# A change to a kernel

A Trainium2 kernel in raw Bass. Each change is traced through the code before it is run; then its result is given, and at the end why.

## The inputs

From the reference program:

~~~python
kernel_name = 'mk_perceiver_d4_seqx_r4_4fa2cb'
~~~

The reference program's inputs, by name, type and shape:

~~~text
x: float32 [2, 256, 256]
ctx_1024: float32 [2, 4096, 256]
mask_BxS2_ik0: int32 [2, 4096]
L0_xattn_q_w: float32 [256, 256]
L0_xattn_q_b: float32 [256]
L0_xattn_k_w: float32 [256, 256]
L0_xattn_k_b: float32 [256]
L0_xattn_v_w: float32 [256, 256]
L0_xattn_v_b: float32 [256]
L0_attn_w_down_q: float32 [128, 256]
L0_attn_w_down_kv: float32 [128, 256]
L0_attn_w_up_q: float32 [1024, 128]
L0_attn_w_up_k: float32 [1024, 128]
L0_attn_w_up_v: float32 [1024, 128]
L0_attn_w_out: float32 [256, 1024]
L0_attn_ln_scale: float32 [256]
L0_attn_ln_bias: float32 [256]
L0_ffn_w1: float32 [1024, 256]
L0_ffn_conv_w: float32 [1024, 1, 3]
L0_ffn_conv_b: float32 [1024]
L0_ffn_w2: float32 [256, 1024]
L1_xattn_Wq: float32 [256, 256]
L1_xattn_Wk: float32 [256, 256]
L1_xattn_Wv: float32 [256, 256]
L1_xattn_Wo: float32 [256, 256]
L1_attn_Wq: float32 [256, 256]
L1_attn_Wk: float32 [256, 256]
L1_attn_Wv: float32 [256, 256]
L1_attn_Wu: float32 [256, 256]
L1_attn_bu: float32 [256]
L1_ffn_gate_w: float32 [256, 16]
L1_ffn_gate_b: float32 [16]
L1_ffn_shared_wg: float32 [256, 128]
L1_ffn_shared_wu: float32 [256, 128]
L1_ffn_shared_wd: float32 [128, 256]
L1_ffn_experts_wg: float32 [16, 256, 128]
L1_ffn_experts_wu: float32 [16, 256, 128]
L1_ffn_experts_wd: float32 [16, 128, 256]
L2_attn_norm_w: float32 [256]
L2_attn_Wq: float32 [256, 1024]
L2_attn_Wkv: float32 [256, 2048]
L2_attn_Wout: float32 [1024, 256]
L2_attn_Wg: float32 [256, 16]
L2_ffn_W_r: float32 [256, 256]
L2_ffn_W_k: float32 [256, 256]
L2_ffn_W_v: float32 [256, 256]
L2_ffn_mu_r: float32 [256]
L2_ffn_mu_k: float32 [256]
L3_xattn_Wq: float32 [256, 256]
L3_xattn_Wk: float32 [256, 256]
L3_xattn_Wv: float32 [256, 256]
L3_xattn_Wp: float32 [256, 256]
L3_xattn_focusing_factor: float32 []
L3_attn_Wqkv: float32 [256, 768]
L3_attn_bqkv: float32 [768]
L3_attn_Wout: float32 [256, 256]
L3_attn_bout: float32 [256]
L3_ffn_wqkv: float32 [2, 256, 1536]
L3_ffn_q_scale: float32 [2, 64]
L3_ffn_k_scale: float32 [2, 64]
L3_ffn_wo: float32 [2, 512, 256]
L3_ffn_ln_g: float32 [2, 256]
L3_ffn_ln_b: float32 [2, 256]
L3_ffn_w1: float32 [2, 256, 1364]
L3_ffn_b1: float32 [2, 1364]
L3_ffn_w2: float32 [2, 682, 256]
L3_ffn_b2: float32 [2, 256]
~~~

## The kernel

This version passes the check below. Parts that the changes do not touch are left out, as marked.

~~~python
from contextlib import ExitStack
import numpy as np
import concourse.bass as bass
from concourse import mybir
F = mybir.dt.float32
R32 = mybir.dt.float32r
BF = mybir.dt.bfloat16
I32 = mybir.dt.int32
ALU = mybir.AluOpType
ACT = mybir.ActivationFunctionType
AX = mybir.AxisListType.X
BIG = float(2.0 ** 100)
# ... lines 13 to 18 stand in the diff
        self.serial = False
    def wait(self, *tokens):
        if self.serial and self.n > self.seen.get(id(self), 0):
            self.eng.wait_ge(self.sem, self.n)
            self.seen[id(self)] = self.n
        for t in tokens:
            if t is None:
                continue
            if isinstance(t, list):
                self.wait(*t)
                continue
            sem, key, value = t
            if self.seen.get(key, 0) < value:
                self.eng.wait_ge(sem, value)
                self.seen[key] = value
    def done(self, ins):
        self.n += 1
        ins.then_inc(self.sem, 1)
        return (self.sem, id(self), self.n)
    def last(self):
        return (self.sem, id(self), self.n) if self.n else None
class Queue:
    def __init__(self, engine, sems):
        self.engine, self.sems, self.count, self.i = engine, sems, [0] * len(sems), 0
    def go(self, out, src, *waits):
        i = self.i
        self.i = (i + 1) % len(self.sems)
        if self.count[i]:
            self.engine.wait((self.sems[i], (id(self), i), self.count[i]))
        self.engine.wait(*waits)
        self.count[i] += 16
        self.engine.eng.dma_start(out, src).then_inc(self.sems[i], 16)
        return (self.sems[i], (id(self), i), self.count[i])
class Slot:
    def __init__(self, ap):
        self.ap, self.free = ap, []
class Ring:
    def __init__(self, aps):
        self.slots, self.i = [Slot(a) for a in aps], 0
    def take(self):
        s = self.slots[self.i]
        self.i = (self.i + 1) % len(self.slots)
        return s
def build(nc, D, out, stage=12):
    ctx = ExitStack()
    with ctx:
        def sb(name, shape, dt=F):
            return ctx.enter_context(nc.sbuf_tensor(name, shape, dt))
        def sem(name):
            return ctx.enter_context(nc.semaphore(name))
        PE = Engine(nc.tensor, sem("s_pe"))
        DV = Engine(nc.vector, sem("s_dve"))
        AC = Engine(nc.scalar, sem("s_act"))
        PO = Engine(nc.gpsimd, sem("s_pool"))
        SP = Engine(nc.sync, sem("s_sp"))
        PO.serial = True
        Q = Queue(SP, [sem(f"s_d{i}") for i in range(100)])
        def now():
            return [PE.last(), DV.last(), AC.last(), PO.last()]
        def mm(o, l, r, *w, start=True, stop=True, inc=None, cols=False):
            PE.wait(*w)
            i = nc.tensor.matmul(o, l, r, start=start, stop=stop, skip_group_check=cols)
            return PE.done(i) if (stop if inc is None else inc) else None
        def tr(o, x, ident, *w):
            PE.wait(*w)
            return PE.done(nc.tensor.transpose(o, x, ident))
        def act(o, x, f, *w, **k):
            AC.wait(*w)
            return AC.done(nc.scalar.activation(o, x, f, **k))
        def ts(o, x, a, b, op0, op1, *w, E=DV, **k):
            E.wait(*w)
            if b is None:
                return E.done(E.eng.tensor_scalar(o, x, a, None, op0, **k))
            return E.done(E.eng.tensor_scalar(o, x, a, b, op0, op1, **k))
        def tt(o, x, y, op, *w, E=DV):
            E.wait(*w)
            return E.done(E.eng.tensor_tensor(o, x, y, op))
        def stt(o, x, s, y, op0, op1, *w, **k):
            DV.wait(*w)
            return DV.done(nc.vector.scalar_tensor_tensor(out=o, in0=x, scalar=s, in1=y, op0=op0, op1=op1, **k))
        def red(o, x, op, *w, **k):
            DV.wait(*w)
            return DV.done(nc.vector.tensor_reduce(o, x, AX, op, **k))
        def cp(o, x, *w, E=DV):
            E.wait(*w)
            if E is AC:
                return E.done(nc.scalar.activation(o, x, ACT.Copy))
            if E is PO:
                return E.done(nc.gpsimd.tensor_scalar(o, x, 1.0, None, ALU.mult))
            return E.done(E.eng.tensor_copy(o, x))
        def rec(o, x, *w):
            DV.wait(*w)
            return DV.done(nc.vector.reciprocal(o, x))
        def fill(o, v, *w, E=PO):
            E.wait(*w)
            return E.done(E.eng.memset(o, v))
        def rsqrt(o, x, c, op, *w):
            a = ts(o, x, c, None, op, None, *w)
            a = act(o, o, ACT.Sqrt, a)
            return rec(o, o, a)
        X = sb("X", [128, NT, 256])
        XN = sb("XN", [128, NT, 256])
# ... lines 121 to 127 stand in the diff
        sel = sb("sel", [128, 17])
        hm8 = sb("hm8", [128, 8])
        bmask = sb("bmask", [128, 2, 256])
        onesf = sb("onesf", [128, 128])
        XR0 = sb("XR0", [128, 1])
        st = sb("st", [128, NT, 6])
        mv = sb("mv", [128, NT, 2])
        rs = sb("rs", [128, NT])
        sm = sb("sm", [128, 256])
        PS = ctx.enter_context(nc.psum_tensor("PS", [128, 8, 512], F))
        banks = Ring([PS[:, i, :] for i in range(8)])
# ... lines 139 to 145 left out
        def wload(t, at, name, kt, n, *w, rows=None):
            v = wview(t, at, kt * n, (kt, n))
            src = D[name] if rows is None else rows
# ... lines 149 to 159 left out
        PE.wait(*cst)
        def layernorm(src, eps, *w, dst=None, E2=PO):
            dst = XN if dst is None else dst
# ... lines 163 to 172 left out
        def turn(src, toks, dst, evac=None, n=2, *w):
# ... lines 174 to 190 left out
        def tokp(lhs, kt, t, Wt, c0, n, toks, bank=None, at=0):
# ... lines 192 to 196 left out
        def selfattn(units, P, Pn, PT, rsum):
# ... lines 198 to 201 left out
            def first(i):
                u = units[i]
                b = banks.take()
                for q in range(2):
                    o = b.ap[:, q * 256:(q + 1) * 256]
                    s = True
                    if u["mask"] is not None:
                        mm(o, idb[:, :], msk[:, u["mask"], q * 256:(q + 1) * 256], b.free, start=True, stop=False)
                        s = False
                    k = mm(o, u["q"][:, q * 128:(q + 1) * 128], u["k"], u["w"], b.free, start=s, stop=True)
                j = i % 4
                nm = rsum[:, j * 8:j * 8 + 2]
                m = red(nm, b.ap.rearrange("p (a b) -> p a b", a=2), ALU.max, k, u_free.get(j), negate=True)
                p = ringP.take()
                ss = rsum[:, j * 8 + 2:j * 8 + 4]
                for q in range(2):
                    e = act(p.ap[:, q * 256:(q + 1) * 256], b.ap[:, q * 256:(q + 1) * 256], ACT.Exp, m, p.free,
                            bias=nm[:, q:q + 1], scale=1.0, accum_out=ss[:, q:q + 1])
                b.free = [e, m]
                r = rec(rsum[:, j * 8 + 4:j * 8 + 6], ss, e)
                rr = rsum[:, j * 8 + 4:j * 8 + 6]
                if u["gate"] is not None:
                    r = tt(rr, rr, u["gate"], ALU.mult, r)
# ... lines 225 to 231 stand in the diff
            def second(i):
                pn, z = S1.pop(i)
                b = banks.take()
                for k in range(2):
                    for q in range(2):
                        t = tr(b.ap[:, k * 256 + q * 128:k * 256 + (q + 1) * 128],
                               pn.ap[:, q * 256 + k * 128:q * 256 + (k + 1) * 128], idf[:, :], z, b.free)
                pn.free = [t]
                pt = ringT.take()
                c = cp(pt.ap, b.ap, t, pt.free, E=(DV, AC)[i % 2])
                b.free = [c]
                S2[i] = (pt, c)
            def third(i):
                pt, c = S2.pop(i)
                pt.free = [units[i]["pv"](pt.ap, c)]
# ... lines 247 to 254 left out
        def add_out(src, kt, Wt, toks, extra=None, dst=None):
            dst = X if dst is None else dst
# ... lines 257 to 273 left out
        m1 = ts(mrow[0:64, 128:256], mf[0:64, :], -BIG, None, ALU.mult, None, m1a)
# ... lines 275 to 281 left out
        b.free = [e]
# ... lines 283 to 287 left out
        b.free = [t_any]
        def load_l0x(*w):
# ... lines 290 to 293 left out
            return dict(q=q[0], k=k[0], v=v[0], tok=[q[1], k[1], v[1]] + c, qb=sm[:, 0:2], kb=sm[:, 2:4])
        def load_l1x(*w):
            r = {}
            tok = []
            for i, n in enumerate("qkvo"):
# ... lines 299 to 301 left out
            return r
        def crossattn(W, lay, xn_tok):
            start = now() + [xn_tok]
            o = 0
            def part(n, dt=F):
                nonlocal o
# ... lines 308 to 335 stand in the diff
                    e = ts(q32[:, m, :], b.ap, W["qb"][:, m:m + 1], 0.25, ALU.add, ALU.mult, k, W["tok"])
                else:
                    for bb in range(2):
                        e = ts(q32[:, m, bb * 256:(bb + 1) * 256], b.ap[:, bb * 256:(bb + 1) * 256],
                               anyk[:, bb:bb + 1], 0.25, ALU.mult, ALU.mult, k, t_any)
                b.free = [e]
                h = cp(qp[0][:, m, :], q32[:, m, :], e)
                r = tt(qr[:, m, :], q32[:, m, :], qp[0][:, m, :], ALU.subtract, h)
                l = cp(qp[1][:, m, :], qr[:, m, :], r)
                l2 = tt(qp[2][:, m, :], qr[:, m, :], qp[1][:, m, :], ALU.subtract, l)
# ... lines 346 to 571 stand in the diff
        def load_l0a(*w):
            r, tok = {}, []
            at = 0
            for n, kt, m in (("dq", 2, 128), ("dkv", 2, 128), ("uq", 1, 1024), ("uqs", 1, 1024), ("uk", 1, 1024),
                             ("uks", 1, 1024), ("uv", 1, 1024), ("o", 8, 256), ("C", 1, 512), ("S", 1, 512)):
                r[n], t = wload(WB, at, "L0a_" + n, kt, m, *w)
                at += kt * m
# ... lines 579 to 585 left out
        tvb = Q.go(vbt, D["L0x_vb"].rearrange("(a n) -> a n", a=1).to_broadcast([128, 256]))
        if "fake0" in D:
            e = Q.go(X[:, :, :], D["fake0"].rearrange("(t p) n -> p t n", p=128), now(), ht)
            cp(XR0[:, :], X[:, 0, 0:1], e)
# ... lines 590 to 607 left out
        def heads64(k2, base):
            QZ = wview(WK, 0, 8192, (16, 512))
            return QZ
        QZ = wview(WK, 0, 8192, (16, 512))
# ... lines 612 to 619 left out
        XR = wview(WK, 30208, 1024, (4, 256))
# ... lines 621 to 629 left out
        W = WL0a
# ... lines 631 to 634 left out
        ht = turn(XR, ln2, HT, affine(g_, b_, W["tok"]))
# ... lines 636 to 641 left out
        def rope(n, ns, src, m, dsts, sc):
# ... lines 643 to 645 left out
            e1 = stt(u.ap, b.ap, sc, W["C"][:, 0, :], ALU.mult, ALU.mult, k, u.free, W["tok"])
            e2 = stt(v.ap, b2.ap, sc, W["S"][:, 0, :], ALU.mult, ALU.mult, k2, v.free)
# ... lines 648 to 656 left out
        def vproj(lhs, kt, Wv, c0, toks, dst=None, n=1024):
# ... lines 658 to 666 left out
        def attn64(nh, wts, mask, gate=None, gtok=None, OTv=None):
            OTv = OT if OTv is None else OTv
            units, held = [], {}
            for bb in range(2):
                for h in range(nh):
                    def pv(PTap, c, bb=bb, h=h):
# ... lines 673 to 702 left out
        XQ = wview(WK, 5120, 1024, (4, 256))
# ... lines 704 to 742 left out
        ht = turn(XQ, xq, HT)
# ... lines 744 to 799 left out
        ht = turn(XN, ln, HT)
        W = WL1x
# ... lines 802 to 830 left out
        ht = turn(XN, ln, HT)
# ... lines 832 to 835 left out
        def attn16(Wq, Wk, Wv, toks, sc, mask, qb=None, kb=None, vb=None):
# ... lines 837 to 888 left out
        W = WL1a
        PO.wait(*s3)
        AC.wait(*s3)
# ... lines 892 to 904 left out
        AC.wait(*s4)
        PO.wait(*s4)
        ln = layernorm(X, 1e-5, s4)
        ht = turn(XN, ln, HT)
# ... lines 909 to 974 left out
        ht = turn(XN, ln, HT)
        S = [wview(WK, 4096 * i, 4096) for i in range(4)]
        CT = Ring([wview(WK, 16384 + 1024 * i, 1024, (2, 512)) for i in range(3)])
        CN = Ring([wview(WK, 19456 + 2048 * i, 2048, (8, 256)) for i in range(3)])
        PT4 = Ring([wview(WK, 25600 + 512 * i, 512) for i in range(4)])
        mxs = wview(WK, 27648, 64)
        for bb in range(2):
# ... lines 982 to 1004 left out
            pend = []
            def pvx(item):
                cn, ld, j0, pts = item
# ... lines 1008 to 1017 left out
            for g in range(8):
                if g % 2 == 0:
                    cn = CN.take()
                    r0 = bb * 4096 + g * 512
                    ld = Q.go(cn.ap, D["ctx"][r0:r0 + 1024, :].rearrange("(t p) n -> p t n", p=128), s5, cn.free)
# ... lines 1023 to 1060 left out
        W = WL2a
# ... lines 1062 to 1074 left out
        ht = turn(XR, xr, HT, scaled)
# ... lines 1076 to 1109 left out
        W = WL2f
        ln = layernorm(X, 1e-5, s7)
        ht = turn(XN, ln, HT)
# ... lines 1113 to 1117 left out
        for f in range(2):
# ... lines 1119 to 1121 left out
            e2 = cp(dv[:, :, 0:1], hv[:, :, 0:1], ht)
# ... lines 1123 to 1143 left out
        s8 = now()
# ... lines 1145 to 1161 left out
        WL3a = load_l3a(s8)
        for e_ in (DV, AC, PO):
            e_.wait(*s8)
        W = WL3x
        ln = layernorm(X, 1e-5, s8)
        ht = turn(XN, ln, HT)
        NB = 4
        o_ = 0
        def part(n):
            nonlocal o_
            v = WK[:, o_:o_ + n]
            o_ += n
            return v
        CT = Ring([part(1024).rearrange("p (a b) -> p a b", a=2) for _ in range(3)])
        AXR = Ring([part(NB * 256).rearrange("p (a b) -> p a b", a=NB) for _ in range(2)])
        NPR = Ring([part(NB * 304).rearrange("p (a h c) -> p a h c", a=NB, h=16) for _ in range(2)])
        RPR = Ring([part(NB * 304).rearrange("p (a h c) -> p a h c", a=NB, h=16) for _ in range(2)])
# ... lines 1179 to 1185 stand in the diff
        GTs = part(1024).rearrange("p (b f c) -> p b f c", b=2, f=2)
        KV = part(2 * 2 * 272).rearrange("p (b c n) -> p b c n", b=2, c=2)
        YY = part(1024).rearrange("p (a b) -> p a b", a=4)
        YYT = part(1024).rearrange("p (a b) -> p a b", a=2)
        epsc = part(1)
# ... lines 1191 to 1197 stand in the diff
        for s in CNR.slots:
            pad.append(fill(s.ap[:, :, 256:257], 1.0, s8))
        focR = Ring([PS[:, i, :] for i in range(4)])
        GB = [Slot(PS[:, 4 + i, :]) for i in range(2)]
        for s in focR.slots + GB:
# ... lines 1203 to 1208 stand in the diff
                if i % 2 == 0:
                    b = focR.take()
                lhs, lt = lhs_of(i)
# ... lines 1212 to 1271 stand in the diff
                n = g * NB + i
                for c in range(2):
                    x = mm(GB[c].ap[:, 0:257], kh.ap[:, i, c * 128:(c + 1) * 128], cn.ap[:, i, 0:257], toks[i], ld,
                           GB[c].free, start=n == 0, stop=n == 31, inc=True)
            kh.free = [x]
            cn.free = [x]
            if g == 7:
                for c in range(2):
# ... lines 1280 to 1301 stand in the diff
        yv_ = []
        for bb in range(2):
            gt = []
            for f in range(2):
                b = banks.take()
                for c in range(2):
                    k = tr(b.ap[:, c * 128:(c + 1) * 128], GS[:, bb, c, f * 128:(f + 1) * 128], idf[:, :], gts, b.free)
                e = cp(GTs[:, bb, f, :], b.ap[:, 0:256], k)
# ... lines 1310 to 1312 left out
            for c in range(2):
                b = banks.take()
                for f in range(2):
                    x = mm(b.ap[:, 0:256], GTs[:, bb, f, c * 128:(c + 1) * 128], W["v"][:, f, :], gt, b.free,
                           start=f == 0, stop=f == 1)
                e = stt(KV[:, bb, c, 0:256], b.ap[:, 0:256], 1.0 / 256, bmask[:, c, :], ALU.mult, ALU.mult, x)
                b.free = [e]
                e2 = ts(KV[:, bb, c, 256:272], hm16[:, c, :], GS[:, bb, c, 256:257], 1.0 / 4096, ALU.mult, ALU.mult, t_hm, gts)
# ... lines 1321 to 1350 left out
        W = WL3a
        ln = layernorm(X, 1e-5, s9)
        ht = turn(XN, ln, HT)
# ... lines 1354 to 1362 left out
        XL = XN
# ... lines 1364 to 1372 left out
        XS = wview(WK, 30208, 1024, (4, 256))
        OT3 = wview(WK, 16384, 2048, (4, 512))
        for l in range(2):
            W = WL3f
            sl = now()
            for e_ in (DV, AC, PO):
                e_.wait(*sl)
# ... lines 1380 to 1389 left out
            def shifted(f, src, dst, k):
                if f == 0:
                    return cp(dst, src, k)
                sv = src.rearrange("p (b t) -> p b t", b=2)
                dv = dst.rearrange("p (b t) -> p b t", b=2)
                return cp(dv[:, :, 1:256], sv[:, :, 0:255], k, zz)
            ht = turn(XL, [xtok] * NT, HT, shifted)
            fin = []
            for which in range(2):
# ... lines 1399 to 1401 left out
                for t in range(NT):
# ... lines 1403 to 1414 left out
                    C = tab[:, t, 0:64] if which == 0 else tab[:, t, 128:192]
# ... lines 1416 to 1419 left out
                    e2 = tt(s3[:, :, 0:32], q3[:, :, 32:64], Sb[:, :, 0:32].to_broadcast([128, 8, 32]), ALU.mult, e, s.free, ttab, E=PO)
                    e2 = tt(s3[:, :, 32:64], q3[:, :, 0:32], Sb[:, :, 32:64].to_broadcast([128, 8, 32]), ALU.mult, e, E=PO)
# ... lines 1422 to 1425 left out
                for m in range(4):
# ... lines 1427 to 1429 left out
                    if which == 0:
                        e = cp(QZ[0:64, 2 * m, :], b.ap[0:64, :], k, zh, E=DV)
                        e2 = cp(QZ[64:128, 2 * m + 1, :], b.ap[64:128, :], k, zh, E=AC)
# ... lines 1433 to 1450 left out
            ht = turn(XS, ln, HT, affine(sm[:, 76:78], sm[:, 78:80], small))
            if l == 0:
                sw = now()
# ... lines 1454 to 1473 left out
            if l == 0:
                sw = now()
# ... lines 1476 to 1482 left out
def host_arrays(v):
# ... lines 1484 to 1495 left out
    ctx = C(v["ctx_1024"]).reshape(8192, 256)
# ... lines 1497 to 1516 left out
    ct = np.repeat(cos.T, 2, axis=0)
# ... lines 1518 to 1583 left out
    ms = [np.where(m, -BIG, 0.0).astype(f).reshape(2, 128, 256).transpose(1, 0, 2).reshape(128, 512) for m in ms]
# ... lines 1585 to 1591 left out
    A["c_hm16"] = hm
    A["c_bmask"] = np.ascontiguousarray(np.repeat(hm, 16, axis=1))
    lo = (np.arange(16)[None, :] < np.arange(16)[:, None]).astype(f)
    A["c_lower"] = np.ascontiguousarray(np.broadcast_to(lo.reshape(1, 256), (128, 256)))
    return A
def program(nc, arrays, stage=12):
# ... lines 1598 to 1603 stand in the diff
    import concourse.bacc as _bacc
    from concourse.bass_utils import run_bass_kernel_spmd as _run
    arrays = host_arrays(inputs)
    nc = _bacc.Bacc("TRN2", target_bir_lowering=False, num_devices=1)
    program(nc, arrays)
    r = _run(nc, [{"in_" + n: a for n, a in arrays.items()}], core_ids=[0])
    return np.asarray(r.results[0]["out_0"]).reshape(2, 256, 256)
~~~

## The check

Each version is built for the chip and then run in the instruction-level simulator with its race detector on. The run must end, and the outputs must be finite and agree with the reference within bounds. A version can fail by a data race, a semaphore race, a deadlock, NaN or inf, wrong values, a read of memory that it has not written, or a refusal by the build. The simulator fills memory that was never written with NaN and refuses most reads of bytes that still belong to an earlier tile.

## Change 1, to the kernel above

~~~diff
--- before.py
+++ after.py
@@ -13,6 +13,7 @@
 MAGIC = 12582912.0
 NT = 4
 HID = 682
+WKN = 34432
 class Engine:
     def __init__(self, eng, sem):
         self.eng, self.sem, self.n, self.seen = eng, sem, 0, {}
@@ -121,7 +122,7 @@
         HT = sb("HT", [128, 2, 512])
         WA = sb("WA", [128, 4096])
         WB = sb("WB", [128, 8704])
-        WK = sb("WK", [128, 33792])
+        WK = sb("WK", [128, WKN])
         idf = sb("idf", [128, 128])
         idb = sb("idb", [128, 128], BF)
         msk = sb("msk", [128, 3, 512], BF)
@@ -225,7 +226,7 @@
                 pn = ringN.take()
                 for q in range(2):
                     z = ts(pn.ap[:, q * 256:(q + 1) * 256], p.ap[:, q * 256:(q + 1) * 256], rr[:, q:q + 1], None,
-                           ALU.mult, None, r, pn.free, E=PO)
+                           ALU.mult, None, r, pn.free)
                 p.free = [z]
                 u_free[j] = z
                 S1[i] = (pn, z)
@@ -308,28 +309,28 @@
                 v = WK[:, o:o + n]
                 o += n
                 return v if dt is F else v.bitcast(dt)
-            KS = [part(2048, BF) for _ in range(3)]
+            KS = [part(2048, BF) for _ in range(4)]
             KH, KM, KL = part(2048, BF), part(2048, BF), part(2048, BF)
             CT = Ring([part(1024).rearrange("p (a b) -> p a b", a=2) for _ in range(2)])
             K32 = Ring([part(512) for _ in range(2)])
             V = [part(4832).rearrange("p (a b) -> p a b", a=32) for _ in range(2)]
-            PR = Ring([part(1024) for _ in range(3)])
+            PR = Ring([part(512) for _ in range(5)])
             QS = part(4096, BF).rearrange("p (h t) -> p h t", h=16)
-            PV = Ring([part(256) for _ in range(2)])
+            PV = Ring([part(256) for _ in range(1)])
             mx = part(64)
-            mxb = part(32, BF)
+            mxb = part(16, BF)
             mxr = part(16)
-            rd = part(16)
-            assert o <= 33792, o
-            ones16 = bmask
-            q32 = V[1][:, :, :].rearrange("p a b -> p (a b)")[:, 0:1024].rearrange("p (a b) -> p a b", a=2)
+            rd = Ring([part(36) for _ in range(2)])
+            assert o <= WKN, o
             qx = V[1][:, :, :].rearrange("p a b -> p (a b)")
+            q32 = qx[:, 0:1024].rearrange("p (a b) -> p a b", a=2)
             qp = [qx[:, 1024 + 512 * i:1536 + 512 * i].bitcast(BF).rearrange("p (a b) -> p a b", a=2) for i in range(3)]
             qr = qx[:, 2560:3584].rearrange("p (a b) -> p a b", a=2)
             qt = []
             DV.wait(*start)
             PO.wait(*start)
             AC.wait(*start)
+            PE.wait(*start)
             for m in range(2):
                 b, k = feat(W["q"], m * 128, 128, HT, 2, [xn_tok, W["tok"]])
                 if lay == 0:
@@ -346,226 +347,241 @@
                 qt += [h, l, l2]
             z1 = fill(QS[96:100, :, :], 1.0, start, E=DV)
             z2 = fill(QS[96:99, :, :], 0.0, z1, E=DV)
-            qsd = {}
-            for hh in range(16):
-                m, r0 = hh // 8, (hh % 8) * 16
-                for j, s in enumerate((0, 1, 2, 0, 1, 0)):
-                    qsd.setdefault(hh, []).append(
-                        Q.go(QS[16 * j:16 * j + 16, hh, :], qp[s][r0:r0 + 16, m, :], qt, start))
-            qdone = [x for v in qsd.values() for x in v]
-            ko = (0, 0, 0, 1, 1, 2)
-            kparts = (KH, KM, KL)
-            kst = []
-            for s in range(3):
-                kst.append(fill(KS[s][96:99, :], 1.0, start, E=PO))
+            free0 = now()
+            kst = [fill(KS[s][96:99, :], 1.0, E=PO) for s in range(4)]
+            sq_ = D["scrq"]
+            qw = [Q.go(sq_[s].rearrange("(m p) t -> p m t", p=128), qp[s], qt, start) for s in range(3)]
+            qd = [Q.go(QS[16 * j:16 * j + 16, :, :], sq_[s].rearrange("(h p) t -> p h t", p=16), qw[s], start)
+                  for j, s in enumerate((0, 1, 2, 0, 1, 0))]
             vc = []
             for s in range(2):
                 vv = V[s]
-                w = qdone if s == 1 else None
-                vc.append([fill(vv[:, :, 136:151], 0.0, start, w, E=PO),
-                           fill(vv[:, :, 0:136].rearrange("p a (h c) -> p a h c", c=17)[:, :, :, 16], 1.0, start, w, E=PO)])
-            kpar_free = [[], ]
-            state = dict(kfree=[], vfree=[[], []], ktok={}, vtok={}, kstfree=[[], [], []], stk={})
-            pj = [Slot(PS[:, 7, :])]
-            pj[0].free = start
-            P1 = Ring([PS[:, 4, :], PS[:, 5, :]])
-            ST = Ring([PS[:, 0:2, :], PS[:, 2:4, :]])
-            PVB = Slot(PS[:, 6, :])
-            for s in P1.slots + ST.slots + [PVB]:
-                s.free = start
+                vc.append(None)
+            def vconst(s, *w):
+                vv = V[s]
+                vc[s] = [fill(vv[:, :, 136:151], 0.0, *w, E=PO),
+                         fill(vv[:, :, 0:136].rearrange("p a (h c) -> p a h c", c=17)[:, :, :, 16], 1.0, *w, E=PO)]
+            vconst(0)
+            ko = (0, 0, 0, 1, 1, 2)
+            kparts = (KH, KM, KL)
+            kfree, vfree = [], [[], []]
+            ktok, vtok, stk, mtok = {}, {}, {}, {}
+            kstfree, mxfree = [[] for _ in range(4)], [[], []]
+            PJ = Ring([PS[:, 6, :], PS[:, 7, :]])
+            P1 = Ring([PS[:, 3, :], PS[:, 4, :]])
+            ST = Ring([PS[:, 0, :], PS[:, 1, :], PS[:, 2, :]])
+            PVB = Slot(PS[:, 5, :])
+            for s in PJ.slots + P1.slots + ST.slots + [PVB]:
+                s.free = free0
             cT = D["ctxT"]
-            def project(g, c):
-                bb, m = g // 2, g % 2
+            def chunk(g, c):
                 ct = CT.take()
+                bb = g // 2
                 src = cT[:, bb * 4096 + c * 512:bb * 4096 + (c + 1) * 512].rearrange("(t p) n -> p t n", p=128)
-                ld = Q.go(ct.ap, src, start, ct.free)
-                b = pj[0]
+                return ct, Q.go(ct.ap, src, start, ct.free)
+            def keys(g, c, ct, ld):
+                m = g % 2
+                b = PJ.take()
                 for k in range(2):
                     x = mm(b.ap, W["k"][:, k, m * 128:(m + 1) * 128], ct.ap[:, k, :], ld, b.free, W["tok"],
                            start=k == 0, stop=k == 1)
+                    if k == 0:
+                        yield
                 k32 = K32.take()
+                sl = slice(c * 512, (c + 1) * 512)
                 if lay == 0:
                     e = act(k32.ap, b.ap, ACT.Identity, x, k32.free, bias=W["kb"][:, m:m + 1], scale=1.0)
+                    h = act(KH[:, sl], b.ap, ACT.Identity, kfree, bias=W["kb"][:, m:m + 1], scale=1.0)
                 else:
                     e = act(k32.ap, b.ap, ACT.Copy, x, k32.free)
+                    h = act(KH[:, sl], b.ap, ACT.Copy, kfree)
+                b.free = [h]
+                ct.free = ct.free + [x]
+                r = tt(k32.ap, k32.ap, KH[:, sl], ALU.subtract, e, h, E=PO)
+                m1 = cp(KM[:, sl], k32.ap, r, kfree, E=DV)
+                l = tt(KL[:, sl], k32.ap, KM[:, sl], ALU.subtract, m1, kfree, E=PO)
+                k32.free = [l]
+                ktok.setdefault(g, []).append(l)
+                yield
+            def values(g, c, ct, ld):
+                m = g % 2
+                b = PJ.take()
+                for t in range(4):
+                    for k in range(2):
+                        x = mm(b.ap[:, t * 128:(t + 1) * 128], ct.ap[:, k, t * 128:(t + 1) * 128],
+                               W["v"][:, k, m * 128:(m + 1) * 128], ld, b.free, W["tok"], start=k == 0, stop=k == 1)
+                    if t < 3:
+                        yield
+                dst = V[g % 2][:, c * 4:c * 4 + 4, 0:136].rearrange("p a (h c) -> p a h c", c=17)[:, :, :, 0:16]
+                e = cp(dst, b.ap.rearrange("p (a h c) -> p a h c", a=4, h=8), x, vfree[g % 2], vc[g % 2], E=AC)
                 b.free = [e]
-                sl = slice(c * 512, (c + 1) * 512)
-                wf = state["kfree"]
-                h = cp(KH[:, sl], k32.ap, e, wf, E=PO)
-                r = tt(k32.ap, k32.ap, KH[:, sl], ALU.subtract, h, E=PO)
-                m1 = cp(KM[:, sl], k32.ap, r, E=PO)
-                l = tt(KL[:, sl], k32.ap, KM[:, sl], ALU.subtract, m1, E=PO)
-                k32.free = [l]
-                state["ktok"].setdefault(g, []).append(l)
+                ct.free = ct.free + [x]
+                vtok.setdefault(g, []).append(e)
                 yield
-                vv = V[g % 2]
-                for hf in range(2):
-                    b = pj[0]
-                    for q in range(2):
-                        t = hf * 2 + q
-                        for k in range(2):
-                            x = mm(b.ap[:, q * 128:(q + 1) * 128], ct.ap[:, k, t * 128:(t + 1) * 128],
-                                   W["v"][:, k, m * 128:(m + 1) * 128], b.free, start=k == 0, stop=k == 1)
-                    dst = vv[:, c * 4 + hf * 2:c * 4 + hf * 2 + 2, 0:136].rearrange("p a (h c) -> p a h c", c=17)
-                    for q in range(2):
-                        e = cp(dst[:, q, :, 0:16], b.ap[:, q * 128:(q + 1) * 128].rearrange("p (h c) -> p h c", c=16),
-                               x, state["vfree"][g % 2], vc[g % 2], E=AC)
-                    b.free = [e]
-                    state["vtok"].setdefault(g, []).append(e)
-                    ct.free = [x]
-                    yield
+            def allof(g, what):
+                for c in range(8):
+                    ct, ld = chunk(g, c)
+                    ct.free = []
+                    yield from what(g, c, ct, ld)
             def stack(s):
                 g, hh = s // 8, s % 8
-                ks = KS[s % 3]
-                tk = state["ktok"][g]
+                ks = KS[s % 4]
                 d = []
                 for j, pn in enumerate(ko):
-                    d.append(Q.go(ks[16 * j:16 * j + 16, :], kparts[pn][16 * hh:16 * hh + 16, :], tk,
-                                  state["kstfree"][s % 3], kst[s % 3]))
+                    d.append(Q.go(ks[16 * j:16 * j + 16, :], kparts[pn][16 * hh:16 * hh + 16, :], ktok[g],
+                                  kstfree[s % 4], kst[s % 4]))
                 d.append(Q.go(ks[99:100, :], scr[lay:lay + 1, (g // 2) * 4096:(g // 2) * 4096 + 4096], md[lay],
-                              state["kstfree"][s % 3]))
-                state["stk"][s] = d
+                              kstfree[s % 4]))
+                stk[s] = d
                 if hh == 7:
-                    state["kfree"] = d
-            state["mtok"] = {}
-            mxfree = [[], []]
-            def pass1_steps(s):
+                    kfree[:] = d
+            def where(s):
                 g, hh = s // 8, s % 8
-                bb, h = g // 2, (g % 2) * 8 + hh
-                ks = KS[s % 3]
+                return g, hh, g // 2, (g % 2) * 8 + hh
+            state = {}
+            def rowmax(s):
+                g, hh, bb, h = where(s)
+                ks = KS[s % 4]
                 mt = mx[:, (s % 2) * 32:(s % 2) * 32 + 32]
-                tk = []
                 for q in range(2):
                     for c in range(8):
                         b = P1.take()
                         x = mm(b.ap, QS[0:100, h, bb * 256 + q * 128:bb * 256 + (q + 1) * 128],
-                               ks[0:100, c * 512:(c + 1) * 512], state["stk"][s], qsd[h], z2, b.free)
+                               ks[0:100, c * 512:(c + 1) * 512], stk[s], qd, z2, b.free)
                         e = red(mt[:, q * 8 + c:q * 8 + c + 1], b.ap, ALU.max, x, mxfree[s % 2])
                         b.free = [e]
-                        tk.append(e)
-                        yield
+                        if q * 8 + c < 15:
+                            yield
                 state["p1"] = x
                 nm = mxr[:, (s % 2) * 8:(s % 2) * 8 + 2]
                 r1 = mxr[:, (s % 2) * 8 + 2:(s % 2) * 8 + 4]
                 nb = mxb[:, (s % 2) * 8:(s % 2) * 8 + 8].rearrange("p (q c) -> p q c", c=4)
-                a = red(nm, mt[:, 0:16].rearrange("p (a b) -> p a b", a=2), ALU.max, tk[-1], mxfree[s % 2], negate=True)
+                a = red(nm, mt[:, 0:16].rearrange("p (a b) -> p a b", a=2), ALU.max, e, mxfree[s % 2], negate=True)
                 h1 = cp(nb[:, :, 0], nm, a)
                 r = tt(r1, nm, nb[:, :, 0], ALU.subtract, h1)
                 h2 = cp(nb[:, :, 1], r1, r)
                 h3 = tt(nb[:, :, 2], r1, nb[:, :, 1], ALU.subtract, h2)
-                state["mtok"][s] = (nb, [h1, h2, h3])
+                mtok[s] = (nb, [h1, h2, h3])
+                yield
             def maxrow(s):
-                g, hh = s // 8, s % 8
-                bb, h = g // 2, (g % 2) * 8 + hh
-                nb, w = state["mtok"][s]
-                b = pj[0]
+                g, hh, bb, h = where(s)
+                nb, w = mtok[s]
+                b = PJ.take()
                 bv = b.ap.bitcast(BF)
                 for q in range(2):
                     PE.wait(w, b.free)
                     x = PE.done(nc.tensor.transpose(bv[96:99, q * 128:(q + 1) * 128], nb[:, q, 0:3], idb[:, :]))
-                e = cp(QS[96:99, h, bb * 256:bb * 256 + 256], bv[96:99, 0:256], x, state["p1x"])
+                e = cp(QS[96:99, h, bb * 256:bb * 256 + 256], bv[96:99, 0:256], x, state["p1"])
                 b.free = [e]
                 mxfree[s % 2] = [x]
                 state["mrow"] = e
-            def finish(s):
-                g, hh = s // 8, s % 8
-                bb, h = g // 2, (g % 2) * 8 + hh
-                pv = PV.take()
-                e = cp(pv.ap, PVB.ap[:, 0:256], state["pvt"], pv.free)
-                PVB.free = [e]
-                b = pj[0]
+            def finish(s, part):
+                g, hh, bb, h = where(s)
+                if part == 0:
+                    pv = PV.take()
+                    e = cp(pv.ap, PVB.ap[:, 0:256], state["pvt"], pv.free)
+                    PVB.free = [e]
+                    state["pvs"] = (pv, e)
+                    return
+                pv, e = state["pvs"]
+                b = PJ.take()
                 for q in range(2):
-                    x = mm(b.ap[:, q * 17:q * 17 + 17], pv.ap[:, q * 128:(q + 1) * 128], sel[:, :], e, b.free)
+                    x = tr(b.ap[:, q * 128:(q + 1) * 128], pv.ap[:, q * 128:(q + 1) * 128], idf[:, :], e, b.free)
                 pv.free = [x]
-                r = rec(rd[:, 0:2], b.ap[:, 0:34].rearrange("p (a b) -> p a b", a=2)[:, :, 16], x, state.get("rdfree"))
+                r_ = rd.take()
+                sm_ = r_.ap[:, 0:34].rearrange("p (a b) -> p a b", a=2)
+                e = red(sm_, b.ap[:, 0:256].rearrange("p (a j c) -> p a c j", a=2, j=4)[:, :, 0:17, :], ALU.add, x, r_.free)
+                b.free = [e]
+                r = rec(r_.ap[:, 34:36], sm_[:, :, 16], e)
                 for q in range(2):
                     t = 2 * bb + q
                     if lay == 0:
-                        e = stt(X[:, t, 16 * h:16 * h + 16], b.ap[:, q * 17:q * 17 + 16], rd[:, q:q + 1],
+                        e = stt(X[:, t, 16 * h:16 * h + 16], sm_[:, q, 0:16], r_.ap[:, 34 + q:35 + q],
                                 X[:, t, 16 * h:16 * h + 16], ALU.mult, ALU.add, r)
                     else:
-                        e = ts(XN[:, t, 16 * h:16 * h + 16], b.ap[:, q * 17:q * 17 + 16], rd[:, q:q + 1], None,
+                        e = ts(XN[:, t, 16 * h:16 * h + 16], sm_[:, q, 0:16], r_.ap[:, 34 + q:35 + q], None,
                                ALU.mult, None, r)
-                b.free = [e]
-                state["rdfree"] = [e]
+                r_.free = [e]
                 return e
-            def projgen(g):
-                for c in range(8):
-                    yield from project(g, c)
             def drain(it):
                 for _ in it:
                     pass
-            drain(projgen(0))
-            stack(0)
-            stack(1)
-            drain(pass1_steps(0))
-            state["p1x"] = state["p1"]
+            NS = 32
+            for c in range(8):
+                ct, ld = chunk(0, c)
+                ct.free = []
+                drain(keys(0, c, ct, ld))
+            vconst(1, qw)
+            for hh in range(3):
+                stack(hh)
+            drain(allof(0, values))
+            drain(rowmax(0))
             maxrow(0)
-            NS = 32
-            todo = None
-            fin = None
             prev = None
+            kwork = vwork = iter(())
             for s in range(NS):
-                g, hh = s // 8, s % 8
-                bb, h = g // 2, (g % 2) * 8 + hh
-                if hh == 0 and g < 3:
-                    todo = None
-                if hh == 5 and g < 3:
-                    pass
-                ks = KS[s % 3]
+                g, hh, bb, h = where(s)
+                if hh == 0:
+                    vwork = allof(g + 1, values) if g < 3 else iter(())
+                if hh == 5:
+                    drain(vwork)
+                    kwork = allof(g + 1, keys) if g < 3 else iter(())
+                ks = KS[s % 4]
                 V_ = V[g % 2]
-                p1 = pass1_steps(s + 1) if s + 1 < NS else iter(())
+                p1 = rowmax(s + 1) if s + 1 < NS else iter(())
                 mrow = state["mrow"]
                 pend = []
-                def flush(item):
-                    c, pr, e = item
+                def flush(c, items):
                     for j in range(4):
+                        pr, e = items[j // 2]
                         x = mm(PVB.ap[32 * j:32 * j + 32, 0:256], V_[:, c * 4 + j, 17 * hh:17 * hh + 32],
-                               pr.ap[:, j * 256:(j + 1) * 256], e, PVB.free, state["vtok"][g], start=c == 0,
+                               pr.ap[:, (j % 2) * 256:(j % 2) * 256 + 256], e, PVB.free, vtok[g], start=c == 0,
                                stop=c == 7, inc=(j == 3), cols=True)
-                    pr.free = [x]
+                    for pr, e in items:
+                        pr.free = [x]
                     state["pvt"] = x
-                for c in range(8):
+                for i in range(16):
                     sT = ST.take()
-                    for j in range(4):
-                        kt = c * 4 + j
-                        x = mm(sT.ap[:, j // 2, (j % 2) * 256:(j % 2) * 256 + 256], ks[0:100, kt * 128:(kt + 1) * 128],
+                    for j in range(2):
+                        kt = i * 2 + j
+                        x = mm(sT.ap[:, j * 256:j * 256 + 256], ks[0:100, kt * 128:(kt + 1) * 128],
                                QS[0:100, h, bb * 256:bb * 256 + 256], mrow, sT.free)
                     pr = PR.take()
-                    e = act(pr.ap, sT.ap.rearrange("p a b -> p (a b)"), ACT.Exp, x, pr.free)
+                    e = act(pr.ap, sT.ap, ACT.Exp, x, pr.free)
                     sT.free = [e]
-                    state["lastS"] = x
-                    for _ in range(3 if c < 4 else 2):
+                    lastS = x
+                    pend.append((pr, e))
+                    if i < 12:
                         next(p1, None)
-                    if c == 1 and prev is not None:
-                        fin = finish(prev)
-                    pend.append((c, pr, e))
-                    if len(pend) > 1:
-                        flush(pend.pop(0))
-                    if todo is not None and c % 1 == 0:
-                        next(todo, None)
-                        if hh >= 5:
-                            next(todo, None)
-                if s == NS - 1:
-                    pass
+                        if i % 3 == 2:
+                            next(p1, None)
+                    if i == 0 and prev is not None:
+                        finish(prev, 0)
+                    if i == 2 and prev is not None:
+                        finish(prev, 1)
+                    if i % 2 == 1 and i >= 3:
+                        flush((i - 3) // 2, [pend.pop(0), pend.pop(0)])
+                    if i % 2 == 0:
+                        next(vwork, None)
+                    next(kwork, None)
                 drain(p1)
-                flush(pend.pop(0))
+                if s + 1 < NS:
+                    maxrow(s + 1)
+                flush(7, [pend.pop(0), pend.pop(0)])
+                kstfree[s % 4] = [lastS]
                 if hh == 7:
-                    state["vfree"][g % 2] = [state["pvt"]]
-                state["kstfree"][s % 3] = [state["lastS"]]
-                if s + 2 < NS:
-                    if (s + 2) % 8 == 0 and todo is not None:
-                        drain(todo)
-                        todo = None
+                    vfree[g % 2] = [state["pvt"]]
+                if hh < 5:
+                    stack(s + 3)
+                elif g < 3 and hh == 6:
+                    drain(kwork)
                     stack(s + 2)
-                if s + 1 < NS:
-                    state["p1x"] = state["p1"]
-                    maxrow(s + 1)
+                    stack(s + 3)
+                elif g < 3 and hh == 7:
+                    stack(s + 3)
                 prev = s
-                if hh == 5 and g < 3:
-                    todo = projgen(g + 1)
-                    state["kneed"] = True
-            return finish(prev)
+            finish(prev, 0)
+            return finish(prev, 1)
         W = load_l0x()
         ln = layernorm(X, 1e-5, xl)
         ht = turn(XN, ln, HT)
@@ -1179,7 +1195,7 @@
         M8R = Ring([part(NB * 128).rearrange("p (a h c) -> p a h c", a=NB, h=16) for _ in range(2)])
         KHR = Ring([part(NB * 256).rearrange("p (a b) -> p a b", a=NB) for _ in range(2)])
         CNR = Ring([part(NB * 260).rearrange("p (a b) -> p a b", a=NB) for _ in range(3)])
-        stR = Ring([part(32) for _ in range(3)])
+        stR = Ring([part(32) for _ in range(4)])
         QH = part(1024).rearrange("p (a b) -> p a b", a=4)
         QHT = part(1024).rearrange("p (a b) -> p a b", a=2)
         GS = part(2 * 2 * 260).rearrange("p (b c n) -> p b c n", b=2, c=2)
@@ -1191,7 +1207,7 @@
         t_eps = fill(epsc, 1e-6, s8)
         hm16 = part(32).rearrange("p (a b) -> p a b", a=2)
         t_hm = Q.go(hm16, D["c_hm16"].rearrange("(t p) n -> p t n", p=128), s8)
-        assert o_ <= 33792
+        assert o_ + 64 <= WKN, o_
         pad = []
         for s in NPR.slots:
             pad.append(fill(s.ap[:, :, :, 16:19], 5.0, s8))
@@ -1203,6 +1219,7 @@
             s.free = list(s8) + [PE.last(), DV.last(), AC.last()]
         def focus(lhs_of, Wm, wtok, dst):
             ax, npr, rpr, m8, sts = AXR.take(), NPR.take(), RPR.take(), M8R.take(), stR.take()
+            axw, nw, rw, mw, sw = [list(u.free) for u in (ax, npr, rpr, m8, sts)]
             sv = sts.ap
             e1 = []
             for i in range(NB):
@@ -1212,60 +1229,51 @@
                 for k in range(2):
                     x = mm(b.ap[:, (i % 2) * 256:(i % 2) * 256 + 256], lhs[k], Wm[:, k, 0:256], lt, wtok, b.free,
                            start=k == 0, stop=k == 1)
-                po = b.ap[:, (i % 2) * 256:(i % 2) * 256 + 256]
-                y0 = act(ax.ap[:, i, :], po, ACT.Copy, x, ax.free, scale=-0.01)
-                e = stt(ax.ap[:, i, :], ax.ap[:, i, :], 1.0, po, ALU.mult, ALU.max, y0, sts.free,
-                        accum_out=sv[:, i:i + 1])
+                if i % 2 == 0:
+                    continue
+                y0 = act(ax.ap[:, i - 1:i + 1, :].rearrange("p a b -> p (a b)"), b.ap, ACT.Copy, x, axw, scale=-0.01)
+                for j in (i - 1, i):
+                    e = stt(ax.ap[:, j, :], ax.ap[:, j, :], 1.0, b.ap[:, (j % 2) * 256:(j % 2) * 256 + 256],
+                            ALU.mult, ALU.max, y0, sw, accum_out=sv[:, j:j + 1])
+                    e1.append(e)
                 b.free = [e]
-                e1.append(e)
             axf = ax.ap.rearrange("p a b -> p (a b)")
             l = act(axf, axf, ACT.Ln, e1, t_eps, bias=epsc[:, 0:1], scale=1.0)
-            z = ts(axf, axf, W["ff"], None, ALU.mult, None, l, W["tok"], E=PO)
+            z = ts(axf, axf, W["ff"], None, ALU.mult, None, l, W["tok"])
             m = red(sv[:, 4:8], ax.ap, ALU.max, z, negate=True)
+            yield
             e2 = []
             for i in range(NB):
                 e2.append(act(ax.ap[:, i, :], ax.ap[:, i, :], ACT.Exp, m, bias=sv[:, 4 + i:5 + i], scale=1.0,
                               accum_out=sv[:, 8 + i:9 + i]))
+            for i in range(NB):
+                src = ax.ap[:, i, :].rearrange("p (h c) -> p h c", c=16)[:, :, ::-1]
+                en = act(npr.ap[:, i, :, 0:16], src, ACT.Copy, e2[i], nw, pad, scale=-1.0)
+            ax.free = [en]
+            yield
             n1 = ts(sv[:, 12:16], sv[:, 0:4], 1.0 / 256, 1e-6, ALU.mult, ALU.add, e1[-1])
             r1 = rec(sv[:, 16:20], sv[:, 8:12], e2[-1])
             f = stt(sv[:, 20:24], sv[:, 12:16], -1.0, sv[:, 16:20], ALU.mult, ALU.mult, n1, r1)
             toks = []
             for i in range(NB):
-                src = ax.ap[:, i, :].rearrange("p (h c) -> p h c", c=16)[:, :, ::-1]
-                e = act(npr.ap[:, i, :, 0:16], src, ACT.Copy, e2[i], npr.free, pad, scale=-1.0)
-                if i == NB - 1:
-                    ax.free = [e]
-                mm8 = []
+                DV.wait(en, mw)
                 for h in range(16):
-                    DV.wait(e, m8.free)
-                    mm8.append(DV.done(nc.vector.max(m8.ap[:, i, h, :], npr.ap[:, i, h, :])))
+                    x = DV.done(nc.vector.max(m8.ap[:, i, h, :], npr.ap[:, i, h, :]))
+            for i in range(NB):
+                DV.wait(x, rw)
                 for h in range(16):
-                    DV.wait(mm8[h], rpr.free)
                     q = DV.done(nc.vector.match_replace(rpr.ap[:, i, h, :], m8.ap[:, i, h, :], npr.ap[:, i, h, :], 0.0))
                 d_, dfree = dst(i)
-                o = ts(d_.rearrange("p (h c) -> p h c", c=16), rpr.ap[:, i, :, 0:16][:, :, ::-1], sv[:, 20 + i:21 + i],
-                       None, ALU.mult, None, q, f, dfree, E=PO)
+                AC.wait(q, f, dfree)
+                o = act(d_.rearrange("p (h c) -> p h c", c=16), rpr.ap[:, i, :, 0:16][:, :, ::-1], ACT.Copy,
+                        scale=sv[:, 20 + i:21 + i])
                 toks.append(o)
             m8.free = [q]
             npr.free = [q]
             rpr.free = [o]
             sts.free = [o]
-            return toks
-        qh = focus(lambda i: ([HT[:, k, i * 128:(i + 1) * 128] for k in range(2)], ht), W["q"], W["tok"],
-                   lambda i: (QH[:, i, :], None))
-        SB = [Slot(PS[:, 6 + i, :]) for i in range(2)]
-        for s in SB:
-            s.free = list(s8) + [PE.last(), DV.last(), AC.last()]
-        qht = []
-        for f in range(2):
-            b = SB[f]
-            for t in range(NT):
-                k = tr(b.ap[:, t * 128:(t + 1) * 128], QH[:, t, f * 128:(f + 1) * 128], idf[:, :], qh[t], b.free)
-            e = cp(QHT[:, f, :], b.ap, k)
-            b.free = [e]
-            qht.append(e)
-        gts = []
-        pend = []
+            yield toks
+        gts, pend = [], []
         def gram(item):
             kh, cn, ld, toks, bb, g = item
             for i in range(NB):
@@ -1280,22 +1288,52 @@
                     e = cp(GS[:, bb, c, 0:257], GB[c].ap[:, 0:257], x, E=AC)
                     GB[c].free = [e]
                     gts.append(e)
-        for bb in range(2):
-            for g in range(8):
-                ct = CT.take()
-                src = D["ctxT"][:, bb * 4096 + g * 512:bb * 4096 + (g + 1) * 512].rearrange("(t p) n -> p t n", p=128)
-                ld = Q.go(ct.ap, src, s8, ct.free)
-                cn = CNR.take()
-                r0 = bb * 4096 + g * 512
-                ld2 = Q.go(cn.ap[:, :, 0:256], D["ctx"][r0:r0 + 512, :].rearrange("(t p) n -> p t n", p=128), s8, cn.free)
-                kh = KHR.take()
-                toks = focus(lambda i: ([ct.ap[:, k, i * 128:(i + 1) * 128] for k in range(2)], ld), W["k"], W["tok"],
-                             lambda i: (kh.ap[:, i, :], kh.free))
-                ct.free = [PE.last()]
-                pend.append((kh, cn, [ld2, pad], toks, bb, g))
-                if len(pend) > 1:
-                    gram(pend.pop(0))
-        gram(pend.pop(0))
+        def unit(u):
+            if u == 0:
+                f = focus(lambda i: ([HT[:, k, i * 128:(i + 1) * 128] for k in range(2)], ht), W["q"], W["tok"],
+                          lambda i: (QH[:, i, :], None))
+                next(f)
+                return f, None
+            bb, g = (u - 1) // 8, (u - 1) % 8
+            ct = CT.take()
+            src = D["ctxT"][:, bb * 4096 + g * 512:bb * 4096 + (g + 1) * 512].rearrange("(t p) n -> p t n", p=128)
+            ld = Q.go(ct.ap, src, s8, ct.free)
+            cn = CNR.take()
+            r0 = bb * 4096 + g * 512
+            ld2 = Q.go(cn.ap[:, :, 0:256], D["ctx"][r0:r0 + 512, :].rearrange("(t p) n -> p t n", p=128), s8, cn.free)
+            kh = KHR.take()
+            f = focus(lambda i: ([ct.ap[:, k, i * 128:(i + 1) * 128] for k in range(2)], ld), W["k"], W["tok"],
+                      lambda i: (kh.ap[:, i, :], kh.free))
+            next(f)
+            ct.free = [PE.last()]
+            return f, (kh, cn, [ld2, pad], bb, g)
+        live = {}
+        for u in range(17 + 3):
+            if u < 17:
+                live[u] = unit(u)
+            if 0 <= u - 1 < 17:
+                next(live[u - 1][0])
+            if 0 <= u - 2 < 17:
+                f, rest = live.pop(u - 2)
+                toks = next(f)
+                if rest is None:
+                    qh = toks
+                else:
+                    kh, cn, lds, bb, g = rest
+                    pend.append((kh, cn, lds, toks, bb, g))
+            if len(pend) > 1 or (pend and u >= 19):
+                gram(pend.pop(0))
+        SB = [Slot(PS[:, 6 + i, :]) for i in range(2)]
+        for s in SB:
+            s.free = list(s8) + [PE.last(), DV.last(), AC.last()]
+        qht = []
+        for f in range(2):
+            b = SB[f]
+            for t in range(NT):
+                k = tr(b.ap[:, t * 128:(t + 1) * 128], QH[:, t, f * 128:(f + 1) * 128], idf[:, :], qh[t], b.free)
+            e = cp(QHT[:, f, :], b.ap, k)
+            b.free = [e]
+            qht.append(e)
         s8b = now()
         for bk in banks.slots:
             bk.free = list(s8b)
@@ -1598,6 +1636,7 @@
     D = {n: nc.dram_tensor("in_" + n, a.shape, mybir.dt.from_np(a.dtype), kind="ExternalInput").ap()
          for n, a in arrays.items()}
     D["scr"] = nc.dram_tensor("scratch_mask", [2, 8192], BF, kind="Internal").ap()
+    D["scrq"] = nc.dram_tensor("scratch_q", [3, 256, 512], BF, kind="Internal").ap()
     out = nc.dram_tensor("out_0", [512, 256], F, kind="ExternalOutput").ap()
     build(nc, D, out, stage)
 def kernel(**inputs):
~~~

### Trace

1. The hunks in order.
 - `WKN = 34432`; WK grows from 33792 to 34432 columns.
 - `selfattn`: the `ts` into `pn.ap` moves from GpSimd to VectorE.
 - `crossattn` layout: four KS, PR 5x512, one PV, `rd` as a ring of two; PE gains a wait on `start`.
 - `crossattn` body: queries go through DRAM `scrq`. New bank split: ST 0-2, P1 3-4, PVB 5, PJ 6-7. `keys`/`values` generators replace `project`. `stack` runs three ahead. `finish` comes in two parts, with a transpose and a reduce.
 - Level 3: stR has 4 slots and the size assert changes.
 - `focus`: becomes a three-stage generator with free lists captured at the start; its final scaling moves to ScalarE.
 - Driver: `unit(u)` with `live` runs stages of units u, u-1 and u-2; the SB transposes move after the loop.
 - `program`: DRAM tensor `scrq` is added.

2. Space. Printed SBUF tensors, bytes per partition: X, XN, HT 12288; WA 16384; WB 34816; WK 137728; idf 512; idb 256; msk 3072; sel 68; hm8 32; bmask 2048; onesf 512; XR0 4; st 96; mv 32; rs 16; sm 1024. Total 208888, against about 208 KiB usable (the Trainium skill, "SBUF — State Buffer"). Lines 139 to 145 are left out and might allocate; the printed total leaves about 3,900 bytes. Crossattn columns: KS 8192, KH/KM/KL 6144, CT 2048, K32 1024, V 9664, PR 2560, QS 4096, PV 256, mx 64, mxb 16, mxr 16, rd 72: 34152, under 34432.

3. `selfattn` on VectorE: SBUF operands, token `r` and the list `pn.free` are waited, and `u_free`, `p.free` carry the new `z`. The wait sets still name the right semaphore, since `done` returns the engine's own.

4. Query path. `qw[s]` writes `scrq[s]` after `qt`; each `qd` waits `qw[s]`, one of the 100 queue semaphores reaching its full count. Rows 0-95 of QS are written by `qd`, rows 96-99 by `z1`, `z2`. `vconst(1, qw)` overwrites V[1], where qp and q32 live. Is qr or q32 still being read? `qw` waited `qt`, which covers the last DVE operations on each. Covered.

5. KS slots. `stack(s+3)` at the end of s uses slot (s-1)%4, and `kstfree` of that slot holds `lastS` of s-1, the last PE score read. Start: stacks 0,1,2; s=0 stacks 3; s=4 stacks 7. At hh=7 within `stack`, `kfree[:] = d` is set, that is at the end of s=4, before `kwork` starts at s=5. At s=6, `drain(kwork)` then stack 8 (slot 0, last used by s=4) and 9 (slot 1, s=5). At s=7, stack 10. `rowmax(8)` runs in s=7, after stack 8. Values of group g+1 are drained at hh=5. These orders hold.

6. Exp and max. ST has three one-bank slots freed by `e`; P1 slots are freed by `red`. `maxrow(s+1)` waits `state["p1"]`, the last rowmax matmul, before writing QS rows 96-98. The flush for c takes two PR items; for i=3 it flushes 0, for i=15 it flushes 6, and the last flush is 7. At most four PR slots are outstanding when the next is taken at odd i (i=3 holds items 0,1,2,3), so five suffice. `finish(prev, 0)` at i=0 evacuates PVB before the first flush at i=3. The reduce reads 256 columns in PSUM viewed [p,a,17,4], one PSUM input, SBUF output; legal.

7. `focus` stage lists. Unit v runs stage 1 in iteration v, stage 2 in v+1, stage 3 in v+2. `nw` is captured at iteration v, before v-2's stage 3 sets `npr.free`. Does ScalarE overwrite npr while DVE's match_replace for v-2 reads it? ScalarE issued `AC.wait(q, f, dfree)` for v-2 in iteration v, before v's stage 2 in v+1, so its strict queue already passed that `q`. Closed by that wait.

8. rpr: `rw` is equally old. Stage 3 of v waits `en` of v, a ScalarE token issued after the `o` operations of v-2, so those reads are finished. m8 follows by the same chain. stR: unit v reuses v-4's slot, whose stage 3 ran in v-2, so `sw` is current. AXR: v-2's `ax.free` was set in iteration v-1. `kh.free` is read lazily in `dst(i)`: stage 3 of v at v+2, after gram(v-2) at v+1. All ordered.

9. CNR, with three slots. In `unit(u)`: `cn = CNR.take()` and `ld2 = Q.go(cn.ap[:, :, 0:256], ..., s8, cn.free)`. Unit 0 takes none. Units 1,2,3 take slots 0,1,2; unit 4 takes slot 0 again. When is slot 0's `free` set? Only in `gram`, by `cn.free = [x]`.
 - u=3: unit(3), then stage 3 of unit 1; `pend` = [1], length 1, no gram.
 - u=4: `unit(4)` runs first. Slot 0's free is still `[]`, so the DMA for rows 1536-2047 waits only `s8` and its own queue semaphore. After that comes stage 3 of unit 2, `pend` = [1,2], and `gram(pend.pop(0))` emits unit 1's matmuls reading `cn.ap[:, i, 0:257]` of slot 0.

10. Can another wait on SP order that DMA after gram(1)? The `ct` load just before it waits `ct.free`, PE.last() at stage 1 of unit 1, which precedes gram(1). Q's own count concerns earlier DMAs. No SP wait names a PE value at or beyond gram(1). Conversely, could gram(1) be ordered after the new load? Its waits are `toks[i]`, unit 1's `ld2`, `pad` and `GB[c].free`; unit 4's matmuls waited `ld` of ct, a different semaphore. Nothing orders them either way, and "DMA: Bandwidth & Descriptors" gives only the completion semaphore as ordering.

11. Middle and last trips: unit 10 reuses unit 7's slot with a `free` from gram(4), while gram(7) is emitted at the end of iteration 10; unit 16 does the same against 13. So each reuse from unit 4 on is unordered against its predecessor's gram. Before the change gram(n-1) was emitted within trip n, so three slots sufficed; the extra two stages lengthened the lifetime and CNR kept `range(3)`.

12. Weighing. The cn slot rewrite is certain in the code: a DMA write and PE reads of the same SBUF bytes without order, which would also give wrong Gram sums. The detector should meet the race first. The other new pipelining closes, and space appears sufficient. Forecast: a data race on CNR between unit 4's load and unit 1's gram matmuls.

Verdict before the run: it fails with a data race (chance of passing: 4 in 100).

### Result

The version failed with a data race.

~~~text
RaceCondition: Single-core race (core 0)
WRITE(WK) without proper synchronization with prior op WRITE(WK) that updates s_d36 to 128, but this WRITE only waited on s_d36 >= 112. Both are SDMA packets (numbered per (queue, engine) ring, over the whole run, in the order their producers registered them): prior is packets on HWDGE queue of SP (qSPDynamicHW) engines 0,1,2,3,4,5,6,7,8,9,10,11,12,13,14,15 (#736 on engine 0); current is packets on HWDGE queue of SP (qSPDynamicHW) engines 0,1,2,3,4,5,6,7,8,9,10,11,12,13,14,15 (#742 on engine 0): same ring (engine 0), but no packet from #736 up to (not including) #742 carries DMB or WB, and a b [cut]
Prior Instruction I-22534 :  SP DMACopy wait:S[s_d36]>=112 out=[dt.float32@WK_set+13056:[[34432, 128], [260, 4], [1, 256]]] in=[dt.float32@in_ctx_set:[[256, 128], [32768, 4], [1, 256]]] queue=qSPDynamicHW mode=Copy oob_is_err=True cce_op=AluOpType.bypass single_packet=False ant_dge_precooked=True  update:S[s_d36]+=16
Current Instruction I-22962 :  SP DMACopy wait:S[s_d42]>=112 out=[dt.float32@WK_set+13056:[[34432, 128], [260, 4], [1, 256]]] in=[dt.float32@in_ctx_set+393216:[[256, 128], [32768, 4], [1, 256]]] queue=qSPDynamicHW mode=Copy oob_is_err=True cce_op=AluOpType.bypass single_packet=False ant_dge_precooked=True  update:S[s_d42]+=16
~~~

## Trying a fix

Step 9 found it. Prior I-22534 (source offset 0, `s_d36` to 128) is unit 1's `ld2`; current I-22962 (offset 393216 = 1536 x 256) is unit 4's, both at `WK` column 13056. The `s_d36` wait of 128 sits in `gram`, emitted later. A fourth CNR slot covers that.

~~~diff
--- before.py
+++ after.py
@@ -1195,5 +1195,5 @@
         M8R = Ring([part(NB * 128).rearrange("p (a h c) -> p a h c", a=NB, h=16) for _ in range(2)])
         KHR = Ring([part(NB * 256).rearrange("p (a b) -> p a b", a=NB) for _ in range(2)])
-        CNR = Ring([part(NB * 260).rearrange("p (a b) -> p a b", a=NB) for _ in range(3)])
+        CNR = Ring([part(NB * 260).rearrange("p (a b) -> p a b", a=NB) for _ in range(4)])
         stR = Ring([part(32) for _ in range(4)])
         QH = part(1024).rearrange("p (a b) -> p a b", a=4)
~~~

Unit 5 is now the first to reuse a slot, unit 1's, and gram(1) is emitted in iteration 4, so `cn.free` names its last matmul. Every later reuse has the same distance. The `pad` loop also fills the new slot. The printed parts grow from 23585 to 24625 columns, well below 34432. A later fault hidden by this stop remains possible, but the other rings close in the recount. Chance of passing: 87 in 100.

The patched version passed the check.

The pass confirms that four slots put each gram before the load that reuses its slot; the patched version was not run on a chip. It cures the fault: from unit 5 on, `cn.free` names the last gram matmul. It gives up 1040 columns of WK and no overlap. With three slots, emitting the pending gram before `unit(u)` should also do, if a single pending item is enough to emit it: at the start of iteration 4 `pend` holds only unit 1, so the test `len(pend) > 1` would hold it back. No number in the try needs correcting; its printed-parts total leaves out any left-out `part` call.

## Why change 1 failed

The deciding rule is in the message and in the Trainium skill, "DMA: Bandwidth & Descriptors": a shared queue does not make an earlier write land before a later one, and is not a substitute for a wait on the completion semaphore. The old loop had the same ring and the same `len(pend) > 1` test, but its second trip emitted the first gram, before slot 0 came round. A chip would likely be harmed too, since PE issues gram(1) after unit 4's projection matmuls, which wait for unit 4's `ct` load, and SP issues the `cn` load right behind that one without waiting for gram(1); not run.

The trace in hindsight. Steps 9 and 10 decided it. The trace paired the load with gram(1)'s reads, and step 12 expected that pair; the message names the two loads, which lack the same wait.

Step 6 is false in "The reduce reads 256 columns": 2 x 17 x 4 is 136 values out of 256.

Step 2 rested partly on left-out lines; the reported run shows that the build fitted. Apart from that count in step 6, the pass supports steps 3 to 8, in the simulator only. The patched version still takes `nw`, `mw` and `rw` at the start of `focus`, so it also runs the older lists that steps 7 and 8 argue are enough. The trace named no second fault, and none showed.

To carry over. When a loop is split into pipelined stages, recount for each ring whether the consumer that sets `free` is emitted before the `take` that reuses the slot or, where it is not, whether a later read of `free` or another wait orders the reuse, including rings whose slot count did not change.
